# A change to a kernel

A Trainium2 kernel in raw Bass. Each change is traced through the code before it is run; then its result is given, and at the end why.

## The inputs

From the reference program:

~~~python
kernel_name = 'mk_cond_seq_d2_seqx_r4_9a159a'
~~~

The reference program's inputs, by name, type and shape:

~~~text
x: float32 [64, 64, 256]
cond_1024: float32 [64, 256]
mask_BxS_bf0: bool [64, 64]
L0_cond_Wqkv: float32 [256, 768]
L0_cond_Wproj: float32 [256, 256]
L0_cond_bproj: float32 [256]
L0_cond_W1: float32 [256, 1024]
L0_cond_b1: float32 [1024]
L0_cond_W2: float32 [1024, 256]
L0_cond_b2: float32 [256]
L0_cond_g1: float32 [256]
L0_cond_be1: float32 [256]
L0_cond_g2: float32 [256]
L0_cond_be2: float32 [256]
L0_cond_Wada: float32 [256, 1536]
L0_cond_bada: float32 [1536]
L1_cond_w_adaln1: float32 [512, 256]
L1_cond_b_adaln1: float32 [512]
L1_cond_w_adaln2: float32 [512, 256]
L1_cond_b_adaln2: float32 [512]
L1_cond_wq: float32 [256, 256]
L1_cond_bq: float32 [256]
L1_cond_wk: float32 [256, 256]
L1_cond_bk: float32 [256]
L1_cond_wv: float32 [256, 256]
L1_cond_bv: float32 [256]
L1_cond_wo: float32 [256, 256]
L1_cond_bo: float32 [256]
L1_cond_w1: float32 [1024, 256]
L1_cond_b1: float32 [1024]
L1_cond_w2: float32 [256, 1024]
L1_cond_b2: float32 [256]
~~~

## The kernel

This version passes the check below. Parts that the changes do not touch are left out, as marked.

~~~python
from contextlib import ExitStack
import numpy as np
import concourse.bass as bass
from concourse import mybir
F32 = mybir.dt.float32
F32R = mybir.dt.float32r
BF16 = mybir.dt.bfloat16
U8 = mybir.dt.uint8
ALU = mybir.AluOpType
ACT = mybir.ActivationFunctionType
AX = mybir.AxisListType
P = 128
NSEQ, S, D = 64, 64, 256
H, HD = 16, 16
MLP = 1024
BS = 8
NB = NSEQ // BS
BT = BS * S
NT = BT // P
KT = D // P
MC = MLP // P
PAIRS = P // (2 * HD)
PP = H // 4
VW = 2 * HD
# ... lines 25 to 29 left out
COLS = {}
# ... lines 31 to 36 left out
ROWS = ("bproj_0", "bproj_1", "b2_0", "b2_1")
# ... lines 38 to 41 left out
        self.attn, self.mlp, self.nxt = at(n), at(n - 1), at(n + 1)
# ... lines 43 to 49 left out
def build(nc, a, out):
    with ExitStack() as ctx:
        def sb(name, shape, dt=F32):
            return ctx.enter_context(nc.sbuf_tensor(name, shape, dt))
        def sem(name):
            return ctx.enter_context(nc.semaphore(name))
# ... lines 56 to 63 left out
        wproj = [sb(f"wproj{l}", [P, KT, D]) for l in range(2)]
# ... lines 65 to 67 left out
        mod_mul = sb("mod_mul", [P, 2, 2, KT, NSEQ])
        mod_add = sb("mod_add", [P, 2, 2, KT, NSEQ])
# ... lines 70 to 74 left out
        condT = sb("condT", [P, KT, NSEQ])
        siluT = sb("siluT", [P, KT, NSEQ])
# ... lines 77 to 101 left out
        table_tmp = pad_bf[:, 0:2 * KT * NSEQ].bitcast(F32).rearrange("p (k n) -> p k n", k=KT)
# ... lines 103 to 121 left out
        wad1 = probsT[:, :, :].rearrange("p k n -> p (k n)").rearrange("p (k n) -> p k n", k=KT)
        wad2 = x_attn[0][:, :, :].rearrange("p t d -> p (t d)").rearrange("p (k n) -> p k n", k=KT)
        bada_gates, gates = gated_a[0:NSEQ, :, :], gated_m[0:NSEQ, :, :]
        bank_s = [ctx.enter_context(nc.psum_tensor(f"bank_s{i}", [P, 512], F32)) for i in range(2)]
        bank_t = [ctx.enter_context(nc.psum_tensor(f"bank_t{i}", [P, 512], F32)) for i in range(2)]
        bank_o = [ctx.enter_context(nc.psum_tensor(f"bank_o{i}", [P, 512], F32)) for i in range(2)]
        attn_num = bank_o[1][:, 0:D]
        bank_l = [ctx.enter_context(nc.psum_tensor(f"bank_l{i}", [P, 512], F32)) for i in range(2)]
# ... lines 130 to 132 left out
        gate_dram = nc.dram_tensor("gate_table", [2, NSEQ, D], F32, kind="Internal").ap()
# ... lines 134 to 139 left out
        silu_ready, mods_done, gates_done, fold_done = sem("silu_ready"), sem("mods_done"), sem("gates_done"), sem("fold_done")
        tables_ready, gates_ready = sem("tables_ready"), sem("gates_ready")
        tables1_ready = sem("tables1_ready")
# ... lines 143 to 161 left out
        spread_done, spread_ready = sem("spread_done"), sem("spread_ready")
        attnT_ready = sem("attnT_ready")
# ... lines 164 to 174 left out
        def up_bank(c):
            return bank_o[c - 2] if c in (2, 3) else bank_l[c % 2]
        def recip_bank(n):
            return (bank_l[0] if n == 0 else bank_o[0])[:, D:2 * D]
        def down_bank(m, t):
            return (bank_s if m == LAST or m == LAST - 1 and t >= 2 else bank_l)[t % 2]
        def norm_m_banks(m):
            return bank_t if m == LAST else bank_l
# ... lines 183 to 193 left out
        def row(name):
            return rows[:, ROWS.index(name), :]
        block = ctx.enter_context(nc.Block())
        @block.sync
        def _(sp):
# ... lines 199 to 212 left out
            sp.dma_start(condT[:, :, :], a["condT"].rearrange("(k p) n -> p k n", p=P)).then_inc(cond_loaded, 16)
# ... lines 214 to 223 left out
            sp.dma_start(bada_gates, a["bada_gates"].unsqueeze(0).to_broadcast([NSEQ, 2, D])).then_inc(bada_loaded, 16)
            sp.dma_start(wad1, a["wad1"].rearrange("(k p) n -> p k n", p=P)).then_inc(wad1_loaded, 16)
            sp.dma_start(wad2, a["wad2"].rearrange("(k p) n -> p k n", p=P)).then_inc(wad1_loaded, 16)
            for l in range(2):
                sp.dma_start(wproj[l][:, :, :], a[f"wproj{l}"].rearrange("(k p) n -> p k n", p=P)).then_inc(wproj_loaded[l], 16)
# ... lines 229 to 273 left out
        def _(pe):
            seen = set()
            def first_use(sem_, value=16):
                if sem_.name not in seen:
                    seen.add(sem_.name)
                    pe.wait_ge(sem_, value)
            def norm_transposes(n, xn_done, done, banks, free):
                for part, tiles in enumerate(PARTS):
                    wait(pe, xn_done, NT * n + tiles.stop)
                    for k in range(KT):
                        if part == 0:
                            free(k)
                        for t in tiles:
                            mm = pe.transpose(banks[k][:, t * P:(t + 1) * P], xn[:, t, k * P:(k + 1) * P], ident[:, :])
                        if part == 1:
                            mm.then_inc(done, 1)
            def split_products(out_, lhs, rhs, hi_ready=None, rest_ready=None):
                terms = ((0, 0), (1, 0), (0, 1))
                passes = [(k, w, x) for k in range(KT) for w, x in terms[:2]] + [(k, *terms[2]) for k in range(KT)]
                for i, (k, w, x) in enumerate(passes):
                    if hi_ready and x == 0 and w == 0:
                        wait(pe, hi_ready[0], hi_ready[1] + k + 1)
                    if rest_ready and i == 2 * KT:
                        wait(pe, *rest_ready)
                    mm = pe.matmul(out_, lhs(k, w, x), rhs(k, w, x), start=(i == 0), stop=(i == len(passes) - 1))
                return mm
            def transposes_a(n, after_step=None):
                def free(k):
                    if after_step is not None:
                        wait(pe, shifted, BS * after_step + 7 + k)
                norm_transposes(n, xn_done_a, xnT_done_a, bank_s, free)
            def transposes_m(m):
                def free(k):
                    if m == LAST:
                        wait(pe, probsT_ready, BS * (m + 1))
                    elif m > 0:
                        wait(pe, *down_read(m - 1, 3 + k))
                norm_transposes(m, xn_done_m, xnT_done_m, norm_m_banks(m), free)
            def first_queries_and_keys():
                outs = [(bank, c * D + j * P) for j in range(KT) for c, bank in enumerate((q_bank[j], k_bank[j]))]
                pe.wait_ge(mod_mul_a, KT)
                for k in range(KT):
                    for w, done in enumerate((wqkv_hi[0], wqkv_lo[0])):
                        pe.wait_ge(done, k + 1)
                        if w == 0:
                            pe.wait_ge(hi_done_a, k + 1)
                        for bank, at in outs:
                            pe.matmul(bank[:, :], wqkv[w][:, k, at:at + P], xm[0][:, k, :], start=(k == w == 0), stop=False)
                pe.wait_ge(lo_done_a, KT)
                for bank, at in outs:
                    for k in range(KT):
                        mm = pe.matmul(bank[:, :], wqkv[0][:, k, at:at + P], xm[1][:, k, :], start=False, stop=(k == KT - 1))
                    mm.then_inc(qk_done, 1)
            def qkv(n, l, st_mlp):
                if n == 0:
                    first_queries_and_keys()
                first_use(wqkv_hi[l], KT)
                first_use(wqkv_lo[l], KT)
                wait(pe, mod_mul_a, KT * (n + 1))
                for j in range(KT if n > 0 else 0):
                    for c, bank in enumerate((q_bank[j], k_bank[j])):
                        at = c * D + j * P
# ... lines 336 to 341 stand in the diff
                        wait(pe, q_act, 4 * n + 2)
                    if t == 3:
                        wait(pe, k_act, 2 * n + 2)
                    split_products(v_at[t], lambda k, w, x: xm[x][:, k, t * P:(t + 1) * P], lambda k, w, x: wqkv[w][:, k, 2 * D:3 * D]).then_inc(v_done, 1)
            def scores(n, l, b, g):
                if g == 0:
                    wait(pe, q_act, 4 * n + 4)
                    wait(pe, k_act, 2 * n + 2)
                    wait(pe, k_dve, 2 * n + 2)
                    if l == 1:
                        wait(pe, pad_ready, b + 1)
                    else:
                        first_use(const_loaded, 32)
                else:
                    wait(pe, shifted, BS * n + 2 * g)
                for u in range(2):
                    r = slice(u * S, (u + 1) * S)
                    if l == 0:
                        dst, mask = bank_s[u][:, :].rearrange("p (x k) -> p x k", k=S), causal[r, :].unsqueeze(1).to_broadcast([S, H // 2, S])
                    else:
                        dst = bank_s[u][:, :].rearrange("p (s x k) -> p s x k", s=2, k=S)
                        mask = pad_bf[r, g * P:(g + 1) * P].rearrange("p (s k) -> p s k", s=2).unsqueeze(2).to_broadcast([S, 2, H // 4, S])
                    pe.matmul(dst, both_halves[r, :], mask, start=True, stop=False)
                for s in (2 * g, 2 * g + 1):
                    for j in range(KT):
                        for u in range(2):
                            r, at, last = slice(u * S, (u + 1) * S), (s % 2 * KT + j) * P, s % 2 == 1 and j == KT - 1
                            mm = pe.matmul(bank_s[u][:, at:at + P].rearrange("p (e k) -> p e k", e=2), qsel[r, j, s, :, :].rearrange("p a q -> p (a q)"),
                                           kpar[r, j, :, s * S:(s + 1) * S], start=False, stop=last)
                            if last:
                                mm.then_inc(scores_done, 1)
            def probs_transposes(n, x):
                wait(pe, probs_ready, BS * n + x + 1)
                if x < 2:
                    wait(pe, v_act, 8 * n + 6 + 2 * x)
                    if n == 0:
                        pe.wait_ge(v_dve, 4)
                        pe.wait_ge(v_first, 2 + 2 * x)
                    else:
                        wait(pe, v_dve, 8 * n + 2 + 2 * x)
                else:
                    wait(pe, probsT_ready, BS * n + x - 1)
                for i in range(4):
                    mm = pe.transpose(bank_t[x % 2][:, i * P:(i + 1) * P], probs_of(n, x)[:, i * P:(i + 1) * P], ident[:, :])
                mm.then_inc(probsT_done, 1)
            def spread_recips(n, t):
# ... lines 388 to 394 stand in the diff
                    wait(pe, *proj_read(n - 1, NT))
                    wait(pe, gelu_done, MC * (n - 1) + 3)
                for s in range(2):
                    mm = pe.transpose(recip_bank(n)[:, s * P:(s + 1) * P], wide[:, s * H // 2:(s + 1) * H // 2, :].rearrange("p h d -> p (h d)"), ident[:, :])
                mm.then_inc(spread_done, 1)
            def pv(n, t):
                wait(pe, probsT_ready, BS * n + 2 * t + 2)
                wait(pe, attnT_ready, NT * n + t)
                if t == 0 and n > 0:
                    wait(pe, gelu_done, MC * (n - 1) + 4)
                for s in range(2):
                    for a in range(2):
                        for pp in range(PP):
                            to, at = a * P + s * S, (s * KT + pp // 2) * P + a * S
                            mm = pe.matmul(attn_num[pp * VW:(pp + 1) * VW, to:to + S], vals[:, 2 * t + s, pp, a, :], probsT[:, pp % 2, at:at + S], start=True, stop=True)
                mm.then_inc(pv_done, 1)
            def project(n, l, t):
                first_use(wproj_loaded[l])
                if n == t == 0:
                    pe.wait_ge(gates_ready, 2)
                elif n == 0:
                    wait(pe, *proj_read(n, t))
                wait(pe, attnT_ready, NT * n + t + 1)
                for k in range(KT):
                    mm = pe.matmul(bank_o[0][:, 0:D], attnT[:, k, t * P:(t + 1) * P], wproj[l][:, k, :], start=(k == 0), stop=(k == KT - 1))
                mm.then_inc(proj_done, 1)
            def up(m, l, c):
                if c == 2:
                    wait(pe, *proj_read(m, NT))
                elif c == 3 and m < 2 * NB - 1:
                    wait(pe, v_act, 8 * (m + 1) + 4)
                    wait(pe, v_dve, 8 * (m + 1))
                elif c == 3:
                    wait(pe, attnT_ready, NT * (m + 1))
                else:
                    wait(pe, gelu_done, MC * m + {4: 1, 5: 2, 6: 5, 7: 6}[c])
                split_products(up_bank(c)[:, :], lambda k, w, x: w1[w][:, k, c * P:(c + 1) * P], lambda k, w, x: xm[x][:, k, :]).then_inc(up_done, 1)
            def up_first_two(m, l):
                first_use(w1_hi[l], KT)
                first_use(w1_lo[l], KT)
                wait(pe, mod_mul_m, KT * (m + 1))
                if m == LAST:
                    wait(pe, *down_read(m - 1, 2))
                for k in range(KT):
                    wait(pe, hi_done_m, KT * m + k + 1)
                    for c in range(2):
                        for w in range(2):
                            pe.matmul(bank_l[c][:, :], w1[w][:, k, c * P:(c + 1) * P], xm[0][:, k, :], start=(k == w == 0), stop=False)
                for c in range(2):
                    for k in range(KT):
                        if c == 0:
                            wait(pe, lo_done_m, KT * m + k + 1)
                        mm = pe.matmul(bank_l[c][:, :], w1[0][:, k, c * P:(c + 1) * P], xm[1][:, k, :], start=False, stop=(k == KT - 1))
                    mm.then_inc(up_done, 1)
            def down(m, l, t, first=0, end=MC):
                bank = down_bank(m, t)
                if first == 0 and m == LAST:
                    wait(pe, *down_read(m, max(t - 1, 0)))
                elif first == 0 and m == LAST - 1 and t >= 2:
                    wait(pe, shifted, BS * (m + 2))
                elif first == 0 and t >= 2:
                    wait(pe, *down_read(m, t - 1))
                elif first == 0:
                    wait(pe, gelu_done, MC * m + 7 + t)
                for c in range(first, end):
                    if t == 0 and m == LAST and c >= 6:
                        wait(pe, hid_lo_dve, c - 5)
                    elif t == 0:
                        wait(pe, hid_lo_done, MC * m + c + 1)
                        first_use(w2_lo[l], MC)
                    for x, w in ((0, 0), (0, 1), (1, 0)):
                        mm = pe.matmul(bank[:, 0:D], hid[x][:, c, t * P:(t + 1) * P], w2[w][:, c, :], start=(c == x == w == 0), stop=(c == MC - 1 and x == 1))
                if end == MC:
                    mm.then_inc(down_done, 1)
            def keep_busy(bank, operand, count):
                for _ in range(count):
                    pe.matmul(bank[:, 0:P], operand, operand, start=True, stop=True)
            def mods(bank, weights, vec):
                for i, w in enumerate(weights):
                    for j in range(KT):
                        for k in range(KT):
                            o0 = (i * KT + j) * NSEQ
                            mm = pe.matmul(bank[:, o0:o0 + NSEQ], w[:, k, j * P:(j + 1) * P], vec[:, k, :], start=(k == 0), stop=(k == KT - 1))
                mm.then_inc(mods_done, 1)
            def mods_m0_and_gates():
                pe.wait_ge(wada_loaded, 16)
                pe.wait_ge(tables_ready, 1)
                mods(bank_l[0], [wada[:, :, at * D:(at + 1) * D] for at in (4, 3)], siluT)
                for g, at in enumerate((2, 5)):
# ... lines 484 to 492 stand in the diff
                    mm = pe.matmul(bank_l[0][:, 0:D], bv_wide[:, k, :], wproj[1][:, k, :], start=(k == 0), stop=(k == KT - 1))
                mm.then_inc(fold_done, 1)
            cond = condT[:, :, :].rearrange("p k s -> p (k s)")
            pe.wait_ge(cond_loaded, 16)
            keep_busy(bank_l[1], cond, 8)
            pe.wait_ge(silu_ready, 1)
            pe.wait_ge(wada_a_loaded, 16)
            mods(bank_l[0], [wada[:, :, at * D:(at + 1) * D] for at in (1, 0)], siluT)
            pe.wait_ge(ident_loaded, 16)
            transposes_a(0)
            keep_busy(bank_l[1], cond, 10)
            def first_attention():
# ... lines 505 to 511 stand in the diff
                def product(t):
# ... lines 513 to 518 stand in the diff
                project(0, 0, 0)
                product(1)
                scores(0, 0, 0, 3)
                transposes(2)
                project(0, 0, 1)
                product(2)
                transposes_a(1, after_step=0)
# ... lines 526 to 531 stand in the diff
                    probs_transposes(n, 2 * t)
                    probs_transposes(n, 2 * t + 1)
                def product(t):
                    pv(n, t)
                    spread_recips(n, t)
                down(m, lm, 0)
                transposes(1)
                down(m, lm, 1, 0, 4)
                product(1)
                transposes(2)
                project(n, l, 1)
                product(2)
                transposes(3)
                project(n, l, 2)
                product(3)
                down(m, lm, 1, 4, MC)
                project(n, l, 3)
# ... lines 549 to 557 stand in the diff
                    if n == 0:
                        pe.wait_ge(zeroed, 1)
                        first_attention()
                        return
                if st.mlp:
                    m, lm, bm = st.mlp
                if not st.attn:
                    transposes_m(m)
                    down(m - 1, lm, 3, 3, MC)
                    up_first_two(m, lm)
                    for c in range(2, MC):
                        up(m, lm, c)
                    for t in range(NT):
                        down(m, lm, t)
                    return
                scores(n, l, b, 0)
                if st.mlp:
                    up_first_two(m, lm)
                    for c in range(2, MC // 2):
                        up(m, lm, c)
                scores(n, l, b, 1)
                def both(what, g):
                    for s in (2 * g, 2 * g + 1):
                        what(n, s)
                both(probs_transposes, 0)
                if st.mlp:
                    up(m, lm, 4)
                    up(m, lm, 5)
                scores(n, l, b, 2)
                pv(n, 0)
                spread_recips(n, 0)
                if st.mlp:
                    up(m, lm, 6)
                    up(m, lm, 7)
                project(n, l, 0)
                scores(n, l, b, 3)
                if n == LAST:
                    last_attention(n, l, m, lm)
                    return
                if st.mlp:
                    down(m, lm, 0)
                both(probs_transposes, 1)
                if st.mlp:
                    down(m, lm, 1, 0, 4)
                pv(n, 1)
                spread_recips(n, 1)
                if st.mlp:
                    down(m, lm, 1, 4, MC)
# ... lines 606 to 625 left out
            bv_wide = cols[:, COLS["bv"][0]:COLS["bv"][0] + KT].unsqueeze(2).to_broadcast([P, KT, P])
# ... lines 627 to 629 left out
        def _(dve):
# ... lines 631 to 634 left out
            def variances(n, part, st_, mv, ve, done, aggr, var, read):
# ... lines 636 to 642 left out
                dve.tensor_scalar(ve[:, tiles.start:tiles.stop], mv[:, tiles.start:tiles.stop, 1], EPS, None, ALU.add).then_inc(var, 1)
# ... lines 644 to 647 left out
            def modulate(n, l, b, norm, banks, xnT_done, mul, add, last=None, soon=False):
                if last:
                    wait(dve, *last)
                def times(k):
# ... lines 652 to 654 left out
                    factor = mod_mul[:, l, norm, k, bass.ds(BS * b, BS)].unsqueeze(2).to_broadcast([P, BS, S])
                    dve.tensor_tensor(tmp, src, factor, ALU.mult).then_inc(mul, 1)
                def plus(k):
                    wait(dve, mul, KT * n + k + 1)
                    tmp = tmp_mod[:, k, :].rearrange("p (s q) -> p s q", q=S)
                    term = mod_add[:, l, norm, k, bass.ds(BS * b, BS)].unsqueeze(2).to_broadcast([P, BS, S])
                    dve.tensor_tensor(tmp, tmp, term, ALU.add).then_inc(add, 1)
# ... lines 662 to 695 left out
            def keys(n, l):
                wait(dve, qk_done, 4 * n + 4)
                for e, name in enumerate(("even", "odd")):
                    if l == 0:
                        i = dve.tensor_scalar(kpar[:, 1, e, :], k_bank[1][:, :], col(name), None, ALU.mult)
                    else:
                        i = dve.tensor_scalar(kpar[:, 1, e, :], k_bank[1][:, :], col("bk", 1), col(name), ALU.add, ALU.mult)
# ... lines 703 to 721 left out
            def row_sums(n, g):
                for x in (2 * g, 2 * g + 1):
                    wait(dve, probs_ready, BS * n + x + 1)
                    dve.tensor_reduce(sums[:, g % 2, :, x % 2, :], probs_of(n, x).rearrange("p (x e k) -> p x e k", e=2, k=S), AX.X, ALU.add).then_inc(sums_done, 1)
# ... lines 726 to 739 left out
            def add_projection(n, l, b, t):
# ... lines 741 to 751 left out
                    src = bank_o[0][:, 0:D]
                wait(dve, res_a_ready, NT * n + t + 1)
                if n == 0:
                    wait(dve, attn_out, NT - 1)
                wait(dve, x_stored, 16 * (n - 1))
                dve.tensor_tensor(x_attn[n % 2][:, t, :], src, x_in[n % 2][:, t, :], ALU.add).then_inc(attn_out, 1)
            def add_down(m, l, b, t):
                wait(dve, down_done, NT * m + t + 1)
                if l == 0:
                    wait(dve, gate_m_loaded, 32 * (b + 1))
                    wait(dve, mlp_out, NT * m + max(t - 1, 0))
                    dve.tensor_tensor(gated_m[:, t % 2, :], down_bank(m, t)[:, 0:D], gate_m[:, t, :], ALU.mult).then_inc(down_gated, 1)
                    return
                wait(dve, res_m_ready, NT * m + t + 1)
                if m == NB and t == 0:
                    wait(dve, mlp_out, NT * NB)
                dve.tensor_tensor(x_attn[m % 2][:, t, :], down_bank(m, t)[:, 0:D], x_attn[m % 2][:, t, :], ALU.add).then_inc(mlp_out, 1)
            dve.wait_ge(setup_exp, 1)
            dve.tensor_scalar(siluT[:, :, :], siluT[:, :, :], 1.0, None, ALU.add).then_inc(setup_dve, 1)
            dve.wait_ge(setup_dve, 1)
            dve.reciprocal(siluT[:, :, :], siluT[:, :, :]).then_inc(setup_dve, 1)
            dve.wait_ge(setup_dve, 2)
            dve.tensor_tensor(siluT[:, :, :], siluT[:, :, :], condT[:, :, :], ALU.mult).then_inc(silu_ready, 1)
            stats_a(0)
            normalise_a(0)
            dve.wait_ge(cols_loaded, 16)
            for i, name in enumerate(("bada_sc_a", "bada_sc_m", "sc1_1", "sc2_1")):
                at = COLS[name][0]
                dve.tensor_scalar(col1[:, 2 * i:2 * i + 2], cols[:, at:at + 2], 1.0, None, ALU.add).then_inc(setup_dve, 1)
            def table_l0(norm, g, be, sh):
                earlier = 6 + 4 * norm
                for k in range(KT):
                    sc_ps = bank_l[0][:, k * NSEQ:(k + 1) * NSEQ]
                    one = col1[:, 2 * norm + k:2 * norm + k + 1]
                    dve.tensor_scalar(mod_mul[:, 0, norm, k, :], sc_ps, one, col(g, k), ALU.add, ALU.mult).then_inc(setup_dve, 1)
                    dve.tensor_scalar(table_tmp[:, k, :], sc_ps, one, col(be, k), ALU.add, ALU.mult).then_inc(setup_dve, 1)
                for k in range(KT):
                    sh_ps = bank_l[0][:, (KT + k) * NSEQ:(KT + k + 1) * NSEQ]
                    dve.wait_ge(setup_dve, earlier + 2 * k + 2)
                    i = dve.scalar_tensor_tensor(out=mod_add[:, 0, norm, k, :], in0=sh_ps, scalar=col(sh, k), in1=table_tmp[:, k, :], op0=ALU.add, op1=ALU.add)
                i.then_inc(tables_ready, 1)
            def table_m0_and_gates():
                dve.wait_ge(mods_done, 2)
                dve.wait_ge(tables_ready, 1)
                table_l0(1, "g2", "be2", "bada_sh_m")
                dve.wait_ge(gates_done, 1)
                dve.wait_ge(bada_loaded, 16)
                for g in range(2):
                    dve.tensor_tensor(gates[:, g, :], bank_o[0][0:NSEQ, g * D:(g + 1) * D], bada_gates[:, g, :], ALU.add).then_inc(gates_ready, 1)
            def fold():
                dve.wait_ge(fold_done, 1)
                dve.wait_ge(rows_loaded, 16)
                dve.tensor_tensor(row("bproj_1"), bank_l[0][:, 0:D], row("bproj_1"), ALU.add).then_inc(tables_ready, 1)
            dve.wait_ge(setup_dve, 6)
            dve.wait_ge(mods_done, 1)
            table_l0(0, "g1", "be1", "bada_sh_a")
            dve.wait_ge(tables_ready, 1)
            modulate_a(0, 0, 0, soon=True)
            rest(0, hi_done_a, lo_done_a)
            stats_a(1)
            keys(0, 0)
            wait(dve, xnT_done_a, KT)
            normalise_a(1)
            dve.wait_ge(zeroed, 1)
            def first_attention():
                table_m0_and_gates()
                row_sums(0, 0)
# ... lines 819 to 825 stand in the diff
                shift(0, 4)
                shift(0, 5)
                add_projection(0, 0, 0, 0)
                divide(0, 1)
                row_sums(0, 2)
                recips(0, 2)
                tile_stats_m(0, 0)
                shift(0, 6)
                shift(0, 7)
                divide(0, 2)
                add_projection(0, 0, 0, 1)
                row_sums(0, 3)
                recips(0, 3)
                modulate_a(1, 0, 1)
                add_projection(0, 0, 0, 2)
                divide(0, 3)
                rest(1, hi_done_a, lo_done_a)
                tile_stats_m(0, 1)
                tile_stats_m(0, 2)
                variances_m(0, 0)
# ... lines 846 to 851 stand in the diff
                add_projection(n, l, b, 0)
                tile_stats_m(n, 0)
                shift(n, 6)
                shift(n, 7)
                row_sums(n, 1)
                recips(n, 1)
                row_sums(n, 2)
                recips(n, 2)
                add_down(m, lm, bm, 0)
                divide(n, 1)
                row_sums(n, 3)
                recips(n, 3)
                add_projection(n, l, b, 1)
                tile_stats_m(n, 1)
                divide(n, 2)
                add_projection(n, l, b, 2)
                tile_stats_m(n, 2)
                variances_m(n, 0)
                divide(n, 3)
                add_projection(n, l, b, 3)
                tile_stats_m(n, 3)
                variances_m(n, 1)
                add_down(m, lm, bm, 1)
            def step(st):
                m = None
                if st.mlp:
                    m, lm, bm = st.mlp
                if not st.attn:
                    normalise_mlp(m, m)
                    add_down(m - 1, lm, bm - 1, 2)
                    modulate(m, lm, bm, 1, norm_m_banks(m), xnT_done_m, mod_mul_m, mod_add_m, soon=True)
                    rest(m, hi_done_m, lo_done_m)
                    add_down(m - 1, lm, bm - 1, 3)
                    for c in (6, 7):
                        wait(dve, hid_hi_done, MC * m + c + 1)
                        dve.tensor_tensor(hid[1][:, c, :], hid_full[:, c % 4, :], hid[0][:, c, :].bitcast(F32), ALU.subtract).then_inc(hid_lo_dve, 1)
                    for t in range(NT):
                        add_down(m, lm, bm, t)
                    return
                n, l, b = st.attn
                if st.mlp:
                    normalise_mlp(m, n)
                if n > 0:
                    keys(n, l)
                if n == 1:
                    dve.wait_ge(tables_ready, 3)
                    dve.wait_ge(tables1_ready, 1)
                if st.mlp:
                    modulate(m, lm, bm, 1, bank_l, xnT_done_m, mod_mul_m, mod_add_m, (lo_done_a, KT * (n + 1)))
# ... lines 901 to 966 left out
        def _(act):
# ... lines 968 to 986 left out
                act.wait_ge(v_done, t + 1)
                src = v_at[t][S:2 * S, :].rearrange("p (a b e d) -> p a b e d", a=PP, b=2, e=2)
                for e in range(2):
                    dst = vals[e * S:(e + 1) * S, 2 * t + 1, :, :, e * HD:(e + 1) * HD]
                    act.activation(dst, src[:, :, :, e, :], ACT.Copy).then_inc(v_first, 1)
            def exps(n, s):
                wait(act, shifted, BS * n + s + 1)
                act.activation(probs_of(n, s), probs_of(n, s), ACT.Exp, scale=SCALE).then_inc(probs_ready, 1)
            def read_probsT(n, s):
                wait(act, probsT_done, BS * n + s + 1)
                wait(act, pv_done, NT * n + s // 2)
                act.activation(probsT[:, s % 2, :], bank_t[s % 2][:, :], ACT.Copy).then_inc(probsT_ready, 1)
            def widen(n, g):
                wait(act, recip_ready, NT * n + g + 1)
                wait(act, spread_done, NT * n + g)
                act.activation(wide[:, :, :], recip[:, :].unsqueeze(2).to_broadcast([P, H, HD]), ACT.Copy).then_inc(wide_ready, 1)
            def read_spread(n, t):
                wait(act, spread_done, NT * n + t + 1)
                wait(act, attnT_ready, NT * n + t)
                act.activation(spread[:, :, :].rearrange("p a (s q) -> p s a q", s=2), recip_bank(n).rearrange("p (s a q) -> p s a q", s=2, a=2), ACT.Copy).then_inc(spread_ready, 1)
            def load_gelu():
                act.wait_ge(pool_const, 1)
                act.activation(gelu_carrier[:, :], half_neg[:, 0:1], ACT.Gelu)
            def gelu(m, l, c):
                wait(act, up_done, MC * m + c + 1)
                wait(act, hid_lo_done, MC * m + c - 3)
                act.activation(hid_full[:, c % 4, :], up_bank(c)[:, :], ACT.Gelu, bias=col(f"b1_{l}", c)).then_inc(gelu_done, 1)
            def hidden_hi(m, c):
                if m == c == 0:
                    for done in (wqkv_lo[0], w1_lo[0]):
                        act.wait_ge(done, KT)
                    act.wait_ge(mods_done, 2)
                    act.wait_ge(gates_done, 1)
                wait(act, gelu_done, MC * m + c + 1)
                if c == 0:
                    wait(act, down_done, NT * m)
                act.activation(hid[0][:, c, :], hid_full[:, c % 4, :], ACT.Copy).then_inc(hid_hi_done, 1)
            def modulated_hi(n, add, hi, read=None):
                if read:
                    wait(act, *read)
                for k in range(KT):
                    wait(act, add, KT * n + k + 1)
                    act.activation(xm[0][:, k, :], tmp_mod[:, k, :], ACT.Copy).then_inc(hi, 1)
            def weights_hi(stages, w, loaded, hi):
                act.wait_ge(loaded, 16 * KT)
                for k in range(KT):
                    act.activation(w[0][:, k, :], stages[:, k, :], ACT.Copy).then_inc(hi, 1)
            def w2_rounded(l, chunks=(0, 4)):
                act.wait_ge(w2_loaded[l], 16)
# ... lines 1036 to 1042 stand in the diff
                        sc_ps = bank_l[1][:, (2 * norm * KT + k) * NSEQ:(2 * norm * KT + k + 1) * NSEQ]
                        sh_ps = bank_l[1][:, ((2 * norm + 1) * KT + k) * NSEQ:((2 * norm + 1) * KT + k + 1) * NSEQ]
                        act.activation(mod_mul[:, 1, norm, k, :], sc_ps, ACT.Identity, bias=col1[:, 4 + 2 * norm + k:5 + 2 * norm + k])
                        i = act.activation(mod_add[:, 1, norm, k, :], sh_ps, ACT.Identity, bias=col(sh, k))
                i.then_inc(tables1_ready, 1)
            act.wait_ge(cond_loaded, 16)
            act.activation(siluT[:, :, :], condT[:, :, :], ACT.Exp, scale=-1.0).then_inc(setup_exp, 1)
            act.wait_ge(cols_loaded, 16)
            for e, name in enumerate(("even", "odd")):
                act.activation(bk_par[:, e:e + 1], col("bk"), ACT.Identity, scale=col(name)).then_inc(bk_ready, 1)
            for j in range(KT):
                for x, name in enumerate(("pair0", "pair1")):
                    act.activation(bq_par[:, 2 * j + x:2 * j + x + 1], col("bq", j), ACT.Identity, scale=col(name)).then_inc(bk_ready, 1)
            weights_hi(stage_wqkv[0], wqkv, wqkv_loaded[0], wqkv_hi[0])
            modulated_hi(0, mod_add_a, hi_done_a)
            act.wait_ge(bk_ready, 6)
            act.wait_ge(zeroed, 1)
            def first_attention():
                widen(0, 1)
                read_probsT(0, 2)
                read_probsT(0, 3)
                read_spread(0, 1)
                exps(0, 4)
                exps(0, 5)
                widen(0, 2)
                read_probsT(0, 4)
                read_probsT(0, 5)
                read_spread(0, 2)
                exps(0, 6)
                exps(0, 7)
                read_probsT(0, 6)
                read_probsT(0, 7)
                widen(0, 3)
                read_spread(0, 3)
                modulated_hi(1, mod_add_a, hi_done_a)
            def last_attention(n):
                exps(n, 4)
                exps(n, 5)
                read_probsT(n, 2)
                read_probsT(n, 3)
                widen(n, 1)
                exps(n, 6)
                read_spread(n, 1)
                exps(n, 7)
                read_probsT(n, 4)
                read_probsT(n, 5)
                widen(n, 2)
                read_spread(n, 2)
                read_probsT(n, 6)
                read_probsT(n, 7)
                widen(n, 3)
                read_spread(n, 3)
            def step(st):
                if st.mlp:
                    m, lm, bm = st.mlp
                if not st.attn:
                    load_gelu()
                    modulated_hi(m, mod_add_m, hi_done_m)
                    for c in range(MC):
                        gelu(m, lm, c)
                        hidden_hi(m, c)
                    return
                n, l, b = st.attn
                queries(n, l, 0)
                keys(n, l)
                queries(n, l, 1)
                values(n, 0)
                values(n, 1)
                if st.mlp:
                    modulated_hi(m, mod_add_m, hi_done_m, (v_done, NT * (n + 1)))
                values(n, 2)
                values(n, 3)
                if n == 0:
                    first_odd_values(2)
                exps(n, 0)
                if n == 0:
                    first_odd_values(3)
                exps(n, 1)
                if n == 0:
# ... lines 1122 to 1128 stand in the diff
                if st.mlp:
                    gelu(m, lm, 0)
                    gelu(m, lm, 1)
                    hidden_hi(m, 0)
                    hidden_hi(m, 1)
                    gelu(m, lm, 2)
                read_probsT(n, 0)
                read_probsT(n, 1)
                if st.mlp:
                    gelu(m, lm, 3)
                    hidden_hi(m, 2)
                    gelu(m, lm, 4)
# ... lines 1141 to 1146 stand in the diff
                    gelu(m, lm, 5)
                read_spread(n, 0)
                if st.mlp:
                    hidden_hi(m, 4)
                    hidden_hi(m, 5)
                    for c in (6, 7):
                        gelu(m, lm, c)
                        hidden_hi(m, c)
                    exps(n, 2)
                    exps(n, 3)
                if n == 0:
                    first_attention()
                    return
                if n == LAST:
                    last_attention(n)
                    return
                for g in range(2, BS // 2):
                    if g == 3:
                        widen(n, 2)
                    read_probsT(n, 2 * g - 2)
                    read_probsT(n, 2 * g - 1)
                    if g == 2:
                        widen(n, 1)
                        exps(n, 4)
                        exps(n, 5)
                    read_spread(n, g - 1)
                    if g == 2:
                        exps(n, 6)
                        exps(n, 7)
                    if n == NB - 1 and g == 2:
                        act.wait_ge(v_done, NT * NB)
                        weights_hi(stage_wqkv[1], wqkv, wqkv_loaded[1], wqkv_hi[1])
                    if n == NB and g == 2:
                        act.wait_ge(up_done, MC * NB)
                        weights_hi(stage_w1[1], w1, w1_loaded[1], w1_hi[1])
                widen(n, 3)
                read_probsT(n, 6)
                read_probsT(n, 7)
                read_spread(n, 3)
                if st.nxt:
                    modulated_hi(st.nxt[0], mod_add_a, hi_done_a)
            schedule(step)
        @block.gpsimd
        def _(pool):
            def rstd(n, part, ve, out_, var, xn_done, done):
                at = slice(PARTS[part].start, PARTS[part].stop)
                wait(pool, var, 2 * n + part + 1)
                wait(pool, xn_done, NT * n)
# ... lines 1195 to 1199 left out
            def residual(i, l, b, kind, tiles=range(NT)):
                x, gate, loaded, ready, gated, bias, xn_done = ((x_in[i % 2], gate_a, gate_a_loaded, res_a_ready, bias_a, row(f"bproj_{l}"), xn_done_a) if kind == "a" else
                                                                (x_attn[i % 2], gate_m, gate_m_loaded, res_m_ready, bias_m, row(f"b2_{l}"), xn_done_m))
# ... lines 1203 to 1205 left out
                for t in tiles:
# ... lines 1207 to 1209 left out
                    pool.tensor_tensor(x[:, t, :], x[:, t, :], gate_bias[:, t % 2, :] if l == 0 else bias, ALU.add).then_inc(ready, 1)
            def add_gated(m, t):
                wait(pool, down_gated, NT * m + t + 1)
                wait(pool, res_m_ready, NT * m + t + 1)
                pool.tensor_tensor(x_attn[m % 2][:, t, :], gated_m[:, t % 2, :], x_attn[m % 2][:, t, :], ALU.add).then_inc(mlp_out, 1)
            def add_first(t):
                wait(pool, proj_gated, t + 1)
                wait(pool, res_a_ready, t + 1)
                pool.tensor_tensor(x_attn[0][:, t, :], gated_a[:, t % 2, :], x_in[0][:, t, :], ALU.add).then_inc(attn_out, 1)
# ... lines 1219 to 1243 left out
            def step(st):
# ... lines 1245 to 1252 left out
                if n == NB:
                    pool.wait_ge(tables_ready, 3)
# ... lines 1255 to 1296 left out
def kernel(**inputs):
# ... lines 1298 to 1316 left out
    arrays = {
        "x": v["x"].reshape(NSEQ * S, D),
        "pad": v["mask_BxS_bf0"].reshape(-1),
        "condT": v["cond_1024"].T,
# ... lines 1321 to 1326 left out
        "wad1": L1["w_adaln1"].T, "wad2": L1["w_adaln2"].T,
# ... lines 1328 to 1335 left out
    out = nc.dram_tensor("out", (NSEQ * S, D), F32, kind="ExternalOutput").ap()
    build(nc, aps, out)
    r = run_bass_kernel_spmd(nc, [{f"in_{k_}": x for k_, x in arrays.items()}], core_ids=[0])
    return r.results[0]["out"].reshape(NSEQ, S, D)
~~~

## The check

Each version is built for the chip and then run in the instruction-level simulator with its race detector on. The run must end, and the outputs must be finite and agree with the reference within bounds. A version can fail by a data race, a semaphore race, a deadlock, NaN or inf, wrong values, a read of memory that it has not written, or a refusal by the build. The simulator fills memory that was never written with NaN and refuses most reads of bytes that still belong to an earlier tile.

## Change 1, to the kernel above

~~~diff
--- before.py
+++ after.py
@@ -336,6 +336,9 @@
                         split_products(bank[:, :], lambda k, w, x: wqkv[w][:, k, at:at + P], lambda k, w, x: xm[x][:, k, :],
                                        *(((hi_done_a, KT * n), (lo_done_a, KT * (n + 1))) if j == c == 0 else ())).then_inc(qk_done, 1)
                 if st_mlp:
+                    if n == 1:
+                        pe.wait_ge(tables_ready, 3)
+                        pe.wait_ge(tables1_ready, 1)
                     transposes_m(st_mlp[0])
                 for t in range(NT):
                     if t == 2:
@@ -388,7 +391,7 @@
                 wait(pe, wide_ready, NT * n + t + 1)
                 wait(pe, spread_ready, NT * n + t)
                 if n == 0:
-                    pe.wait_ge(tables_ready, 3)
+                    pe.wait_ge(tables_ready, 2)
                 elif t > 0:
                     wait(pe, *proj_read(n, t))
                 else:
@@ -484,9 +487,10 @@
                     for k in range(KT):
                         mm = pe.matmul(bank_o[0][0:NSEQ, g * D:(g + 1) * D], siluT[:, k, :], wada[:, k, at * D:(at + 1) * D], start=(k == 0), stop=(k == KT - 1))
                 mm.then_inc(gates_done, 1)
-            def mods_l1_and_fold():
+            def mods_l1(norm):
                 pe.wait_ge(wad1_loaded, 32)
-                mods(bank_l[1], [w[:, :, h * D:(h + 1) * D] for w in (wad1, wad2) for h in range(2)], condT)
+                mods(bank_l[1][:, 2 * norm * KT * NSEQ:], [(wad1, wad2)[norm][:, :, h * D:(h + 1) * D] for h in range(2)], condT)
+            def fold():
                 first_use(wproj_loaded[1])
                 pe.wait_ge(tables_ready, 2)
                 for k in range(KT):
@@ -505,7 +509,7 @@
                 scores(0, 0, 0, 0)
                 mods_m0_and_gates()
                 scores(0, 0, 0, 1)
-                mods_l1_and_fold()
+                mods_l1(0)
                 def transposes(t):
                     probs_transposes(0, 2 * t)
                     probs_transposes(0, 2 * t + 1)
@@ -513,6 +517,7 @@
                     pv(0, t)
                     spread_recips(0, t)
                 transposes(0)
+                mods_l1(1)
                 scores(0, 0, 0, 2)
                 product(0)
                 transposes(1)
@@ -526,6 +531,7 @@
                 transposes(3)
                 project(0, 0, 2)
                 product(3)
+                fold()
                 project(0, 0, 3)
             def last_attention(n, l, m, lm):
                 def transposes(t):
@@ -549,9 +555,6 @@
                 down(m, lm, 2)
                 down(m, lm, 3, 0, 3)
             def step(st):
-                if st.mlp and st.mlp[0] == 0:
-                    pe.wait_ge(tables_ready, 3)
-                    pe.wait_ge(tables1_ready, 1)
                 if st.attn:
                     n, l, b = st.attn
                     qkv(n, l, st.mlp)
@@ -819,7 +822,6 @@
                 recips(0, 0)
                 shift(0, 2)
                 shift(0, 3)
-                fold()
                 row_sums(0, 1)
                 recips(0, 1)
                 divide(0, 0)
@@ -846,6 +848,7 @@
                 add_projection(0, 0, 0, 3)
                 tile_stats_m(0, 3)
                 variances_m(0, 1)
+                fold()
             def last_attention(n, l, b, m, lm, bm):
                 divide(n, 0)
                 shift(n, 5)
@@ -1036,7 +1039,7 @@
                 for c in chunks:
                     act.activation(w2[0][:, c:c + 4, :], stage_w2[:, c:c + 4, :], ACT.Copy).then_inc(w2_hi[l], 4)
             def tables_l1():
-                act.wait_ge(mods_done, 3)
+                act.wait_ge(mods_done, 4)
                 act.wait_ge(setup_dve, 6)
                 for norm, sh in enumerate(("sh1_1", "sh2_1")):
                     for k in range(KT):
@@ -1122,7 +1125,6 @@
                     weights_hi(stage_w1[0], w1, w1_loaded[0], w1_hi[0])
                     w2_rounded(0, (0,))
                     widen(0, 0)
-                    w2_rounded(0, (4,))
                 if n == NB + 1:
                     act.wait_ge(down_done, NT * NB)
                     w2_rounded(1)
@@ -1141,6 +1143,7 @@
                 else:
                     exps(n, 2)
                     exps(n, 3)
+                    w2_rounded(0, (4,))
                     tables_l1()
                 if st.mlp:
                     hidden_hi(m, 3)
~~~

### Trace

1. Hunks in order.
 - PE `qkv`: at n == 1 the waits `tables_ready` 3 and `tables1_ready` 1 now stand just before `transposes_m`, which writes bank_l.
 - PE `spread_recips`: at n == 0 the `tables_ready` threshold goes from 3 to 2. It writes bank_l[0] columns 256:512.
 - PE `mods_l1_and_fold` becomes `mods_l1(norm)`, one half of bank_l[1] per call, and `fold()`, bank_l[0] columns 0:256 with `fold_done`.
 - PE `first_attention`: `mods_l1(0)` after scores 1, `mods_l1(1)` after `transposes(0)`, `fold()` after `product(3)`.
 - PE `step`: the waits at its head are removed.
 - DVE: `fold()` moves from after `shift(0, 3)` to the end of `first_attention`.
 - ACT: `tables_l1` waits for `mods_done` 4, and `w2_rounded(0, (4,))` moves to just before it.

2. `mods_l1` shapes. One `mods` call has 2 weights, 2 values of j and 2 values of k, with o0 = 0, 64, 128, 192. For norm 0 the slice is `bank_l[1][:, 0:]`, columns 0:256. For norm 1, 2*1*2*64 = 256, so columns 256:512. `tables_l1` reads sc at (2*norm*KT + k)*64, which is 0, 64 and 256, 320, and sh at 128, 192 and 384, 448. The layout matches. Each `start=True` clears the bits of the whole bank, but groups are issued one after another, so no open sum is lost.

3. `mods_done` count. The setup call gives 1, `mods_m0_and_gates` gives 2, `mods_l1(0)` gives 3 and `mods_l1(1)` gives 4. All come from PE in order. The ACT wait for 4 covers both halves, so ACT does not read bank_l[1] while PE is still filling it. `hidden_hi` asks for 2 and `table_m0_and_gates` for 2, both unaffected.

4. Are wad1 and wad2 still intact when read? wad1 lies in probsT. `read_probsT(0, 0)` writes probsT after `probsT_done` 1, which is attached to a transpose issued after `mods_l1(0)`. Matmuls complete in program order on PE, so norm 0 has finished reading wad1. wad2 lies in x_attn[0]. `mods_l1(1)` reads it after `transposes(0)`, when probsT may already be overwritten, but `(wad1, wad2)[1]` is wad2 only. x_attn[0] is first written by the projection additions, `add_first` waiting for `proj_gated`, and `project(0, 0, 0)` comes later on PE. The overlay holds.

5. Can the order deadlock? ACT does `read_probsT(0, 0)`, `(0, 1)`, `exps(0, 2)`, `exps(0, 3)`, w2, then `tables_l1`. PE reaches `mods_l1(1)` after `transposes(0)`, which needs only probabilities 0 and 1, values and the weights already loaded. ACT is not needed in between. PE `fold` waits for `tables_ready` 2, raised by `table_l0(1, ...)` early on DVE. DVE `fold` waits for `fold_done`, raised before `project(0, 0, 3)`. DVE's preceding `add_projection(0, 0, 0, 3)` needs `project(0, 0, 3)`, which PE reaches without DVE's fold. There is no cycle.

6. Threshold 2 in `spread_recips`. bank_l[0] before it holds the m0 modulation sums in 0:256, read by DVE in `table_l0(1, ...)`, whose last instruction raises `tables_ready` to 2. The earlier PSUM reads are on the same strict FIFO queue. The old fold product no longer sits there at this time, so 2 frees the bank for t = 0. For t = 1, 2, 3 `wait(pe, spread_ready, NT * n + t)` covers ACT's previous read.

7. Now the other direction: what frees bank_l[0] for the moved `fold`? PE order at the end is `project(0, 0, 2)`, `pv(0, 3)`, `spread_recips(0, 3)`, `fold()`, `project(0, 0, 3)`. `recip_bank(0)` is `bank_l[0][:, D:2 * D]`. The two transposes into it end with `spread_done` = 4. ACT `read_spread(0, 3)` waits for `spread_done` 4 and `attnT_ready` 3, then reads all 128 partitions of bank_l[0] columns 256:512 and only then raises `spread_ready` to 4.

8. PE's `fold` waits are `first_use(wproj_loaded[1])` and `pe.wait_ge(tables_ready, 2)`. The second was already met for the spreads. The first concerns a DMA issued long before on the sync queue. The last `spread_ready` value PE has seen is 3, from `spread_recips(0, 3)`. The wait that would imply the last read, `attnT_ready` 4 in `project(0, 0, 3)`, comes after `fold`. So `pe.matmul(bank_l[0][:, 0:D], bv_wide..., start=(k == 0))` is unordered with ACT's read.

9. Do the disjoint columns save it? 0:256 and 256:512 of fp32 make one 2 KiB bank, and both accesses span all four quadrants. The Trainium skill's PSUM page says that a TensorE write and a ScalarE read of one bank and quadrant collide even at disjoint columns, raising an error and giving wrong reads. Its rule is to guard by bank. Overlap is the natural timing: ACT starts when the last transpose completes, and PE starts the two 256-column fp32 matmuls at that same point. In the old order, with `tables_ready` 3, the two uses of this bank were kept apart both ways, since fold and its DVE read preceded every spread. The new order lost the fold side of that separation.

10. Is there a similar problem for t < 3 or in bank_l[1]? No: `fold` is issued once, after all spreads. DVE's fold read of bank_l[0] follows `fold_done`. It also follows `divide(0, 3)`, whose operand depends on the last spread, so DVE and ACT do not meet there. bank_l[1] has only the modulation sums and `tables_l1`.

11. Step 1 head waits. In `qkv(1, ...)` the q and k products now run before the fold read is known finished. In the steady state `transposes_m` writes bank_l right behind q and k without a wait for their readers, so q_bank and k_bank are evidently elsewhere; their definitions are left out. `transposes_m(0)` is the first bank_l writer of that step and has both waits in front of it. Row bproj_1 is rewritten by DVE before `tables_ready` 3, and Pool waits for 3 at n == NB.

12. `w2_rounded(0, (4,))` runs later on the same ACT queue, still before any hidden work of step 1. Its Pool consumers are left out; counts of `w2_hi` are unchanged, 4 and then 8.

13. Weighing: shapes, counts, overlays and progress close. What remains is bank_l[0], with PE `fold` writing 0:256 while ACT `read_spread(0, 3)` reads 256:512, and no wait between them. The bytes are disjoint, so values might come out right in a simulator without a bank rule, but the check counts bank conflicts as races. The forecast is a race report on that PSUM bank late in the first attention.

Verdict before the run: it fails with a data race (chance of passing: 14 in 100).

### Result

The version failed with a data race.

~~~text
PsumBankConflict: PSUM bank conflict (core 0): Activation READ(bank_l0) and the earlier PE WRITE(bank_l0) both use PSUM bank 6, partitions 0-31, and nothing orders them: the earlier instruction is PE instruction #270 and engine Activation is only synchronized with PE instructions through #268.
Prior Instruction I-573 :  PE Matmult out=[dt.float32@bank_l0_set:[[512, 128], [1, 256]]] in=[dt.float32@wproj1_set+256:[[512, 128], [1, 256]], dt.float32@cols_set+37:[[50, 128], [0, 128]]] start_tensor_calc=False stop_tensor_calc=True tile_size=(128, 128) tile_position=(0, 0)  update:S[fold_done]++1
Current Instruction I-11306 : ACT Activation wait:S[attnT_ready]>=3 out=[dt.float32@spread_set:[[256, 128], [64, 2], [128, 2], [1, 64]]] in=[dt.float32@bank_l0_set+256:[[512, 128], [1, 256]], 0, 1, 0] func=ActivationFunctionType.Copy  update:S[spread_ready]++1
~~~

## Trying a fix

Steps 7 to 9 of the trace found this fault. PE instruction #270 is `fold`'s product, marked by `fold_done`; the ACT read waiting for `attnT_ready` 3 is `read_spread(0, 3)`, synchronized only through #268. PE `fold` must wait for `spread_ready` 4, the completion of that read.

~~~diff
--- before.py
+++ after.py
@@ -493,4 +493,5 @@
             def fold():
                 first_use(wproj_loaded[1])
+                pe.wait_ge(spread_ready, NT)
                 pe.wait_ge(tables_ready, 2)
                 for k in range(KT):
~~~

The four reads `read_spread(0, 0)` to `read_spread(0, 3)` raise `spread_ready` to NT, and the last needs only `spread_done` 4 and `attnT_ready` 3, both available without `fold`, so no cycle appears. The next increment needs a later PE spread. DVE's read follows `fold_done` and is ordered too. The remaining risk is a hidden fault: the later `w2_rounded` or q and k banks in left-out lines. Chance of passing: 87 in 100.

The patched version passed the check.

The run confirms the order of `read_spread(0, 3)` before `fold`; the patched version was not run on a chip. The patch cures the fault and keeps all of change 1. It gives up the overlap of PE's fold product with ACT's last spread read, a conflict within one bank. The worry about `w2_rounded` and the q and k banks rested on left-out lines; the pass reports nothing there, without testing either hunk alone.

## Why change 1 failed

The rule is the PSUM page's in the Trainium skill: TensorE and ScalarE may not use one bank and quadrant at once, even at disjoint columns. In the passing kernel the fold product stood before the first spread on PE, so the `spread_done` that `read_spread` waits for, a later PE increment, ordered this pair; `pe.wait_ge(tables_ready, 3)` before the first spread kept the spreads behind DVE's fold read. The page measured such overlaps on trn2 as `PSUM_COLLISION` with wrong reads, so on a chip the read could return wrong data whenever the two overlap; this kernel was not run there.

The trace in hindsight. Steps 7 to 9 decided it. Step 10 has one false phrase: "bank_l[1] has only the modulation sums and `tables_l1`". `keep_busy(bank_l[1], cond, 8)` and `keep_busy(bank_l[1], cond, 10)` also write it, earlier on the same PE queue, and `transposes_m(0)` writes it later, behind `tables1_ready` 1, so nothing follows from the slip.

Step 11 inferred where `q_bank` and `k_bank` lie from left-out lines, and step 12 left the consumers open. The pass of the patched version shows that the check finds no fault in the moved waits, overlays or `w2_rounded`. The failure message shows that the check has a bank rule, as step 13 took it to have.

To carry over. When a PSUM write is moved to a later point, list every read and write by another engine in the same bank and quadrants that may still be running at its new place, disjoint columns included, and find what orders each against it. A lowered threshold such as 3 to 2 may have carried such an order for another pair in the bank.
